# Node features through incidence, attention and graph convolution layers, sparse adjacency

A Trainium2 kernel in Tile, and a series of changes to it. Each change is traced through the code, then its result is given.

The kernel takes the nodes in tiles of up to 128 rows; `CHUNKS` has one entry per tile, 22 in all. In the first layer `stats_to` loads adjacency rows, counts signs and ranks columns group by group, and queues `search` jobs in `todo`, which `do_next` works off. `gathers_to` then fetches the adjacency parts and feature rows that `incidence` scales and pairs, and TensorE sums the pairs of each tile in PSUM while VectorE and ScalarE prepare the next tiles. Later parts gather the same listed rows for the graph layers, and a block under `tc.If(general > 0)` computes everything densely. Data dependencies between tiles give the waits, each tag has a fixed number of slots, and `tc.issue_after` adds ordering edges on one engine.

## The inputs

The reference program's inputs, by name, type and shape:

~~~text
x: float32 [2708, 512]
adj: float32 [2708, 2708]
L1_gnn_Wks: float32 [8, 512, 64]
L1_gnn_Wqs: float32 [8, 512, 64]
L1_gnn_Wvs: float32 [8, 512, 64]
L1_gnn_Wo: float32 [8, 64, 512]
L2_gnn_W1: float32 [512, 512]
L2_gnn_b1: float32 [512]
L2_gnn_W3: float32 [512, 512]
L2_gnn_b3: float32 [512]
L2_gnn_Wf: float32 [512, 512]
L2_gnn_bf: float32 [512]
L3_gnn_W: float32 [512, 512]
L3_gnn_b: float32 [512]
~~~

## The kernel

This version passes the check below. Parts that the changes do not touch are left out, as marked.

~~~python
from contextlib import ExitStack
from functools import partial
import concourse.bass as bass
import concourse.tile as tile
from concourse import mybir
from concourse.masks import make_identity
from concourse._compat import with_exitstack
FP = mybir.dt.float32
FR = mybir.dt.float32r
BF = mybir.dt.bfloat16
HF = mybir.dt.float16
U32 = mybir.dt.uint32
U8 = mybir.dt.uint8
I32 = mybir.dt.int32
AF = mybir.ActivationFunctionType
ALU = mybir.AluOpType
AX = mybir.AxisListType
PSUM = bass.MemoryType.PSUM
DRAM = bass.MemoryType.DRAM
P = 128
LN_EPS = 1e-5
NORM_EPS = 1e-12
MASK_SCALE = 1e16
SCORE_MAX = 1e8
SHIFT = 4096.0
UP = 1.0 + 2.0**-13
EPS12 = 2.0**-12
DENSE = 6
LEAD = 3
CHUNKS = (0, 10, 9, 8, 7, 7, 7, 7, 6, 6, 6, 6, 6, 6, 6, 5, 6, 5, 5, 5, 5, 2)
# ... lines 31 to 50 left out
):
    nc = tc.nc
    N, D = x.shape
    H, _, DK = wk_d.shape
    NT = (N + P - 1) // P
    NFULL = N // P
    TAIL = N - NFULL * P
    NCD = D // P
    BLK = 512
    NB = (N + BLK - 1) // BLK
    UNIT = 4
    assert N % UNIT == 0
    NCH = 8 * ((max(CHUNKS) + 7) // 8)
    NCA = max(CHUNKS)
    NCL = max(CHUNKS[LEAD:])
    def rows(t):
        return min(P, N - t * P)
    def dense_of(m):
        return 0 if m == NT - 1 else DENSE
    const = ctx.enter_context(tc.tile_pool(name="const", bufs=1))
    dram = ctx.enter_context(tc.tile_pool(name="dram", bufs=1, space=DRAM))
    ident = const.tile([P, P], FP, name="ident")
    make_identity(nc, ident)
    ones = const.tile([P, P], FP, name="ones")
    nc.gpsimd.memset(ones, 1.0)
    eps = const.tile([P, 1], FP, name="eps")
    nc.gpsimd.memset(eps, LN_EPS)
    x1 = [dram.tile([P, D], FP, name=f"x1_{t}") for t in range(NT)]
    x2 = [dram.tile([P, D], FP, name=f"x2_{t}") for t in range(NT)]
    hid = dram.tile([N + 1, D], FP, name="hid")
    hidr = dram.tile([N + 1 - DENSE * P, D], FP, name="hidr")
    y = dram.tile([N, D], FP, name="y")
    h0d = dram.tile([N + 1, D], FP, name="h0d")
    g1d = dram.tile([N + 1, D], FP, name="g1d")
    g2d = dram.tile([N + 1, D], FP, name="g2d")
    listed = [dram.tile([P, max(CHUNKS[m], 1), rows(m)], FP, name=f"lst_{m}") for m in range(NT)]
    nonzero = [
        dram.tile([P, dense_of(m) + CHUNKS[m], rows(m)], U8, name=f"nz_{m}") for m in range(NT)
    ]
    GROUP, QUAD = 3, P // 4
    NGROUP = (NT + GROUP - 1) // GROUP
    BEHIND = DENSE * P
    WIDE, LOW = (N - BEHIND) // 4, BEHIND // 2
    assert WIDE * 4 == N - BEHIND and WIDE < BLK and LOW * 2 == BEHIND
    cnt_b = dram.tile([NGROUP + 1, P, WIDE], BF, name="cnt_b")
    cnt_l = dram.tile([NGROUP + 1, P, LOW], BF, name="cnt_l")
    rank_b = dram.tile([NGROUP, GROUP, 4 * WIDE + 1], HF, name="rank_b")
    rank_l = dram.tile([1, N + 1], HF, name="rank_l")
    idx = const.tile([P, NT], U32, name="idx")
    BAD_NEG, BAD_MANY, BAD_BOUND = NT, 2 * NT, 3 * NT
    bad = const.tile([P, 3 * NT + 1], FP, name="bad")
    nc.gpsimd.memset(bad, 0.0)
    flag = const.tile([P, 1], I32, name="flag")
    idx_g = const.tile([P, NT, NCH], U32, name="idx_g")
    rdeg = const.tile([P, NT], FP, name="rdeg")
    ones_b = const.tile([P, 1], BF, name="ones_b")
    nc.gpsimd.memset(ones_b, 1.0)
    adj_units = bass.AP(adj_t.tensor, 0, [[UNIT, N * N // UNIT], [1, UNIT]])
    def span(t):
        return slice(t * P, t * P + rows(t))
    def project(acc, hT, n, w):
        for c in range(NCD):
            nc.tensor.matmul(
                acc[:n], hT[:, c, :n], w[:, c, :], start=(c == 0), stop=(c == NCD - 1)
            )
    def behind(dst, last):
        nc.vector.tensor_copy(dst, last)
    def load_w(pool, src, name, first=None):
        w = pool.tile([P, NCD, D], FP, name=name)
        if first:
            first(w)
        nc.sync.dma_start(out=w, in_=src.rearrange("(c p) k -> p c k", p=P))
        return w
    def norm(pool, xt, n, dst, func=AF.Identity):
        stats = pool.tile([P, nc.vector.BN_STATS_DIM], FP, name="stats")
        nc.vector.bn_stats(stats[:n], xt[:n])
        mv = pool.tile([P, nc.vector.BN_AGGR_DIM], FP, name="mv")
        nc.vector.bn_aggr(mv[:n], stats[:n])
        rstd = pool.tile([P, 1], FP, name="rstd")
        nc.scalar.activation(rstd[:n], mv[:n, 1:2], AF.Sqrt, bias=eps[:n])
        nc.vector.reciprocal(rstd[:n], rstd[:n])
        shift = pool.tile([P, 1], FP, name="shift")
        shifted = nc.vector.tensor_scalar(
            shift[:n], mv[:n, 0:1], rstd[:n], -1.0, op0=ALU.mult, op1=ALU.mult
        )
        return shifted.ins, nc.scalar.activation(
            dst[:n], xt[:n], func, scale=rstd[:n], bias=shift[:n]
        ).ins
    def transpose_relu(psum, hn, n, dst):
        pt = psum.tile([P, NCD, P], FP, name="pt")
        for c in range(NCD):
            nc.tensor.transpose(pt[:, c, :n], hn[:n, c * P : (c + 1) * P], ident[:n, :n])
        nc.scalar.activation(dst, pt[:, :, :n], AF.Relu)
# ... lines 144 to 155 left out
    def split_w(pool, raw, tag, first=None):
        w = [pool.tile([P, NCD, D], FR, name=f"{tag}{i}") for i in range(3)]
        for c in range(NCD):
            if first:
                first(w[0][:, c, :])
            split_b(*(part[:, c, :] for part in w), raw[:, c, :])
        return w
    short = ctx.enter_context(ExitStack())
    wset = short.enter_context(tc.tile_pool(name="wset", bufs=1))
    with tc.tile_pool(name="l0_slab", bufs=2) as slabs, tc.tile_pool(
        name="l0_h", bufs=1
    ) as hp, tc.tile_pool(name="l0_w", bufs=2) as wp, tc.tile_pool(
        name="l0_acc", bufs=2, space=PSUM
    ) as ps_acc, tc.tile_pool(name="l0_small", bufs=1, space=PSUM) as ps_small, tc.tile_pool(
        name="l0_list", bufs=3, space=PSUM
    ) as ps_list, tc.tile_pool(name="l0_tr", bufs=1, space=PSUM) as ps_tr, tc.tile_pool(
        name="l0_y", bufs=1, space=PSUM
    ) as ps_y:
        zero = wp.tile([1, D], FP, name="xt", bufs=3)
# ... lines 175 to 178 left out
        idx_a = hp.tile([P, NT, NCH], U32, name="idx_a")
        tops = hp.tile([P, NT, 8], FP, name="tops")
        at_top = hp.tile([P, NT, 8], U32, name="at_top")
        cnts, sums_sgn, ends, caps = (
            hp.tile([P, NT], FP, name=name) for name in ("cnts", "sums_sgn", "ends", "caps")
        )
        tiny = hp.tile([P, 1], FP, name="tiny")
# ... lines 186 to 193 left out
        def flags():
            score = wp.tile([P, NT, 2], FP, name="score", bufs=1)
# ... lines 196 to 203 left out
        counts = hp.tile([P, GROUP, QUAD], BF, name="counts")
# ... lines 205 to 207 left out
        ahead_of = hp.tile([P, P], FP, name="ahead_of")
# ... lines 209 to 211 left out
        place_i = hp.tile([P, NCH], I32, name="place_i")
        nc.gpsimd.iota(place_i, pattern=[[P, NCH]], base=1, channel_multiplier=1)
        places = hp.tile([P, NCH], FP, name="places")
        nc.vector.tensor_copy(places, place_i)
        pending, pending_c = [], []
        def in_slab():
            return slabs.tile([P, N], FP, name="ar", bufs=3).bitcast(HF)
        def count(masks):
            ms = list(masks)
            r, g = len(ms), NGROUP if ms[0] == 0 else ms[0] // GROUP
            for num, w, first, dst in ((2, LOW, 0, cnt_l), (4, WIDE, BEHIND, cnt_b)):
                bank = ps_list.tile([P, BLK], FP, name="list")
                for b in range(num):
                    c0 = first + b * w
                    for i, m in enumerate(ms):
                        n = rows(m)
                        nc.tensor.matmul(
                            bank[b * QUAD : (b + 1) * QUAD, :w],
                            counts[:n, m % GROUP, :],
                            masks[m][:n, c0 : c0 + w],
                            start=(i == 0),
                            stop=(i == r - 1),
                        )
                k = num * QUAD
                t = hp.tile([P, w], BF, name=f"counts{num}")
                nc.scalar.copy(t[:k], bank[:k, :w])
                pending_c.append(
                    lambda t=t, k=k, dst=dst: nc.sync.dma_start(out=dst[g, :k], in_=t[:k])
                )
            return t
        def degrees():
# ... lines 243 to 245 left out
            deg = ps_list.tile([P, NT], FP, name="list")
# ... lines 247 to 258 left out
        def load_counts(g, r, dst):
            for num, w, first, src in ((2, LOW, 0, cnt_l), (4, WIDE, BEHIND, cnt_b)):
                nc.sync.dma_start(
                    out=dst[:, first : first + num * w].rearrange("i (b w) -> i b w", b=num),
                    in_=src[g, : num * QUAD].rearrange("(b i) w -> i b w", b=num)[:r],
                )
        def rank_blocks(ms, last_block):
            wide = WIDE
            row_end = hp.tile([P, WIDE + 1], HF, name="rk")
            rk, end = row_end[:, :wide], row_end[:, wide : wide + 1]
            sums = wp.tile([P, 1], FP, name="sums")
            nc.vector.tensor_scalar(
                rk, last_block, 1.0, None, op0=ALU.min, op1=ALU.add, accum_out=sums
            )
            return partial(rank_rest, ms, row_end, sums)
        def rank_rest(ms, row_end, sums):
            wide = WIDE
            rk, end = row_end[:, :wide], row_end[:, wide : wide + 1]
            offs = wp.tile([P, 1], FP, name="offs")
            ahead = ps_list.tile([P, BLK], FP, name="list")
            nc.tensor.matmul(ahead[:, :1], ahead_of, sums, start=True, stop=True)
            nc.scalar.copy(offs, ahead[:, :1])
            nc.vector.tensor_tensor_scan(rk, rk, rk, offs[:, 0:1], ALU.add, ALU.max)
            nc.vector.tensor_scalar_add(end, row_end[:, wide - 1 : wide], 1.0)
            for b in range(4):
                w = wide + b // 3
                nc.sync.dma_start(
                    out=rank_b[ms[0] // GROUP, : len(ms), b * wide : b * wide + w],
                    in_=row_end[b * QUAD : b * QUAD + len(ms), :w],
                )
        def rank_rows(ms):
            both = in_slab()
            m = ms[-1]
            r = m % GROUP + 1
            first = dense_of(m) * P
# ... lines 294 to 306 left out
        def load_ranks(m):
            first = dense_of(m) * P
            num = N - first
            if first:
                ranks = slabs.tile([P, N + 1 - BEHIND], HF, name="ranks", bufs=2)
                q = m % GROUP
                row = rank_b[m // GROUP, q : q + 1, : num + 1]
            else:
                ranks, row = in_slab(), rank_l
            ranks = ranks[:, : num + 1]
            nc.sync.dma_start(out=ranks, in_=row.to_broadcast([P, num + 1]))
            ranks_of[m] = ranks
        def search(m):
# ... lines 320 to 324 left out
            want = wp.tile([P, NCH], FP, name="want")
            nc.vector.tensor_scalar(want, places, end, None, op0=ALU.min)
            for c0 in range(0, CHUNKS[m], 8):
                c = slice(c0, c0 + 8)
                at = wp.tile([P, 8], U32, name="found")
# ... lines 330 to 346 left out
        NGG = NT - DENSE
        h0 = {}
        def load_h0(ts):
            for t in ts:
                h0[t] = hp.tile([P, D], FP, name=f"h{t}")
                nc.sync.dma_start(out=h0[t][: rows(t)], in_=x[span(t)])
        def norm_h0(ts):
            for t in ts:
                n = rows(t)
                norm(wp, h0[t], n, h0[t], AF.Relu)
                nc.gpsimd.dma_start(out=h0d[span(t)], in_=h0[t][:n])
        wv = wset.tile([P, H, NCD, DK], FP, name="wa0")
        wo = wset.tile([P, NCD, D], FP, name="wa1")
        def load_values():
            nc.scalar.dma_start(
                out=wv.rearrange("p h c k -> p h (c k)"),
                in_=wv_d.rearrange("h (p c) k -> p h (c k)", c=NCD),
            )
            nc.scalar.dma_start(out=wo, in_=wo_d.rearrange("(c p) k -> p c k", p=P))
        def value_weights():
            wvo = hp.tile([P, NCD, D], FP, name="wvo")
            wvt = wset.tile([P, NCD, D], FP, name="wa2")
            for r in range(NCD):
                pt = ps_tr.tile([P, NCD, P], FP, name="pt")
# ... lines 371 to 377 left out
            for r in range(NCD):
                acc = ps_y.tile([P, D], FP, name="yacc")
# ... lines 380 to 383 left out
        def load_scores(last):
            for i, src in enumerate((wq_d, wk_d)):
                wqk = wset.tile([P, NCD, D], FP, name=f"wa{i}")
                wqk = wqk.rearrange("p c k -> p (c k)")
                behind(wqk[:1, :1], last)
                nc.sync.dma_start(
                    out=wqk, in_=src.rearrange("h (a b) k -> (h a) (b k)", a=P // H)
                )
                scores.append(wqk)
        def score_bound(last):
            sq = hp.tile([P, 2], FP, name="sq")
# ... lines 395 to 397 left out
            tot = ps_small.tile([P, P], FP, name="rb")
# ... lines 399 to 405 left out
        FIRST = list(range(LEAD, LEAD + GROUP))
        ZERO = list(range(LEAD))
        LATE = FIRST + ZERO[1:]
        masks, row, slab = {}, {}, {}
        def load_slab(m):
            n = rows(m)
            if m in slab:
                return
            slab[m] = slabs.tile([P, N], FP, name="ar", bufs=3)
            nc.sync.dma_start(out=slab[m][:n], in_=adj[m * P : m * P + n])
        def count_signs(m):
            sgn = slabs.tile([P, N], BF, name="sgn", bufs=GROUP)
            nc.scalar.activation(sgn, slab[m], AF.Sign, accum_out=sums_sgn[:, m : m + 1])
            nc.scalar.activation(sgn, sgn, AF.Relu, accum_out=cnts[:, m : m + 1])
        def row_norm(m):
# ... lines 421 to 423 left out
            if m in LATE:
                cnt = sum_sgn = wp.tile([P, 1], FP, name="sum_sgn", bufs=4)
            rn, deg = (wp.tile([P, 1], FP, name=name, bufs=10) for name in ("rn", "deg"))
            sgn = slabs.tile([P, N], BF, name="sgn", bufs=GROUP)
# ... lines 428 to 435 left out
        def row_sum(m):
# ... lines 437 to 439 left out
            rsum = wp.tile([P, 1], FP, name="rsum")
# ... lines 441 to 445 left out
        def attended(m):
            n = rows(m)
            cols = slice(m * P, m * P + n)
            ar = slab.pop(m)
            nc.vector.tensor_max(ar[:n, cols], ar[:n, cols], ident[:n, :n])
            nc.vector.max(tops[:n, m, :], ar[:n])
            nc.vector.max_index(at_top[:n, m, :], tops[:n, m, :], ar[:n])
        gathers, gather_slot = {}, [0]
        def gather_adj(m):
            n, num = rows(m), CHUNKS[m]
            for c0 in range(0, num, NCL):
                k = min(NCL, num - c0)
                ac = slabs.tile([P, NCL, P], FP, name="ac", bufs=3)
# ... lines 459 to 471 left out
        def gather_rows(m):
            gs = []
            for c in range(CHUNKS[m]):
                g = hp.tile([P, D], FP, name=f"h{DENSE + gather_slot[0] % NGG}")
# ... lines 476 to 494 left out
        def load_block(m, ts):
            n, k = rows(m), rows(ts[0])
            at = slabs.tile([P, PIECE0, P], FP, name="at", bufs=3)
            nc.sync.dma_start(
                out=at[:k, : len(ts), :n],
                in_=adj_t[
                    ts[0] * P : ts[0] * P + k * len(ts), m * P : m * P + n
                ].rearrange("(t p) m -> p t m", p=k),
            )
            return at, k
        def incidence(m):
            n = rows(m)
            rn = row[m][0]
            rb = ps_small.tile([P, P], FP, name="rb")
            nc.tensor.matmul(
                rb[:, :n], rn[:n].to_broadcast([n, P]), ident[:n, :n], start=True, stop=True
            )
            def add_head(inc, a, k, num):
                nc.vector.scalar_tensor_tensor(
                    inc,
                    a,
                    0.0,
                    rb[:k, :n].unsqueeze(1).to_broadcast([k, num, n]),
                    op0=ALU.is_gt,
                    op1=ALU.mult,
                )
                nc.vector.tensor_tensor(inc, inc, a, ALU.add)
            pairs = []
            if m >= LEAD:
                pieces = [tiles_d] if dense_of(m) else []
            else:
                pieces = in_order if m + 1 < LEAD else dense_last
            for ts in pieces:
                at, k = blocks.pop(m) if m in blocks else load_block(m, ts)
                d = (slice(0, k), slice(0, len(ts)), slice(0, n))
                inc = slabs.tile([P, PIECE0, P], FP, name="inc", bufs=3)
                add_head(inc[d], at[d], k, len(ts))
                pairs += [(inc[:k, i, :n], h0[t][:k]) for i, t in enumerate(ts)]
            if m >= LEAD:
                ac, gs = gathers.pop(m)
                pending.append(lambda: nc.sync.dma_start(out=listed[m], in_=ac))
                inc = slabs.tile([P, NCL, P], FP, name="incl")[:, : CHUNKS[m], :n]
                add_head(inc, ac, P, CHUNKS[m])
                nc.vector.tensor_tensor(
                    ac[:1, 0, :1], ac[:1, 0, :1], inc[:1, 0, :1], ALU.min
                )
                pairs += [(inc[:, c, :], g) for c, g in enumerate(gs)]
            return pairs
        order_n = ZERO[:1] + FIRST + ZERO[1:] + list(range(LEAD + GROUP, NT))
        normed, near, far = [0], [LEAD], [LEAD]
        listable = set()
        todo, first_of_sum = [], [None]
        def do_next(num=1):
            if num and todo[num:] and todo[num].func is rank_rest:
                num += 1
            for job in todo[:num]:
                if job.func is search and job.args[0] not in ranks_of:
                    load_ranks(job.args[0])
                if job.func is rank_rest:
                    with tc.issue_after(first_of_sum[0]):
                        job()
                else:
                    job()
                if job.func is search:
                    listable.add(job.args[0])
            del todo[:num]
            for job in todo[:2]:
                if job.func is not search:
                    break
                if job.args[0] not in ranks_of:
                    load_ranks(job.args[0])
        def stats_to(m):
            while normed[0] <= order_n.index(m):
                t = order_n[normed[0]]
                do_next()
                load_slab(t)
                if normed[0] + 1 < NT:
                    load_slab(order_n[normed[0] + 1])
                row_norm(t)
                row_sum(t)
                if t == 0 or t % GROUP == GROUP - 1 or t >= NT - 2:
                    last_block = count(masks)
                    if t not in ZERO:
                        if dense_of(t):
                            rest = rank_blocks(list(masks), last_block)
                            if t == FIRST[-1]:
                                rest()
                            else:
                                todo.append(rest)
                        else:
                            flush_counts()
                            todo.append(partial(rank_rows, list(masks)))
                        todo.extend(partial(search, k) for k in masks)
                        do_next(0)
                    masks.clear()
                if t in LATE:
                    slab.pop(t)
                else:
                    attended(t)
                normed[0] += 1
        def gathers_to(m):
            while near[0] <= min(m + 1, NT - 1) and near[0] in listable:
                gather_adj(near[0])
                near[0] += 1
            while far[0] <= min(m, near[0] - 1):
                gather_rows(far[0])
                far[0] += 1
        last_yo = [None]
        def after(m, hn):
            n = rows(m)
            if hn is not None:
                hTs[m] = wp.tile([P, NCD, P], FP, name="hT")
                transpose_relu(ps_tr, hn, n, hTs[m][:, :, :n])
                return
            hT = hTs.pop(m)
            yacc = ps_y.tile([P, D], FP, name="yacc")
            project(yacc, hT, n, wvo)
            yo = wp.tile([P, D], FP, name="yo")
            last_yo[0] = nc.scalar.copy(yo[:n], yacc[:n]).ins
            pending.append(
                lambda: nc.sync.dma_start(out=y[m * P : m * P + n], in_=yo[:n])
            )
        def load_x(m):
            n = rows(m)
            xs[m] = wp.tile([P, D], FP, name="xt", bufs=3)
            nc.sync.dma_start(out=xs[m][:n], in_=x[m * P : m * P + n])
        def store(m, xt):
            n = rows(m)
            pending.append(lambda: nc.sync.dma_start(out=x1[m][:n], in_=xt[:n]))
        def flush_counts():
            for issue in pending_c:
                issue()
            pending_c.clear()
        def flush():
            flush_counts()
            for issue in pending:
                issue()
            pending.clear()
# ... lines 633 to 640 left out
        norm_h0(range(4))
        incs, hns, xs, hTs = {0: incidence(0)}, {}, {}, {}
        stats_to(FIRST[0])
        wvo = value_weights()
        norm_h0(range(4, 10))
        stats_to(FIRST[1])
        norm_h0(range(10, 16))
        stats_to(FIRST[2])
        norm_h0(range(16, NT))
        gathers_to(LEAD)
        load_x(0)
        for m in range(NT):
            n = rows(m)
            if m + 1 < NT:
                load_x(m + 1)
            if m + 2 < NT and m + 2 >= LEAD and dense_of(m + 2):
                blocks[m + 2] = load_block(m + 2, tiles_d)
            flush()
            acc = ps_acc.tile([P, D], FP, name="acc")
            pairs = incs.pop(m)
            for i, (a, g) in enumerate(pairs):
                product = nc.tensor.matmul(
                    acc[:n], a, g, start=(i == 0), stop=(i == len(pairs) - 1)
                )
                first_of_sum[0] = first_of_sum[0] if i else product.ins
                if i + 1 == min(DENSE, len(pairs)) and LEAD <= m + 1 < NT:
                    with tc.issue_after(product.ins):
                        incs[m + 1] = incidence(m + 1)
            if m + 1 < LEAD:
                stats_to(m + 1)
                incs[m + 1] = incidence(m + 1)
            if m > 1:
                with tc.issue_after(first_of_sum[0]):
                    after(m - 2, None)
            if m:
                after(m - 1, hns.pop(m - 1))
# ... lines 677 to 680 left out
            hns[m] = wp.tile([P, D], FP, name="hn")
            last_v, last_s = norm(wp, xt, n, hns[m])
            store(m, xt)
            if normed[0] == NT:
                do_next(2 if NT - 8 < m < NT - 4 else 1)
            stats_to(min(2 * m + 6, m + 8, NT - 1))
            gathers_to(m + 2)
            if m == NT - 4:
                degrees()
            for i, t in enumerate(LATE):
                if m == (NT - 8 + i if i < 2 else NT - 6 + i):
                    load_slab(t)
                if i < 2 and m == NT - 7 + i:
                    with tc.issue_after(last_v), tc.issue_after(last_s):
                        count_signs(t)
                        attended(t)
                if i == 2 and m == NT - 3:
                    with tc.issue_after(last_s):
                        count_signs(t)
            if m + 8 == NT + 1:
                todo.append(partial(rank_rows, list(range(1, LEAD))))
                todo.extend(partial(search, k) for k in range(1, LEAD))
            if m == NT // 2:
                load_scores(xt[:1, :1])
# ... lines 705 to 729 left out
    wsetb = short.enter_context(tc.tile_pool(name="wsetb", bufs=1))
    gq = short.enter_context(tc.tile_pool(name="gq", bufs=1))
    gp = short.enter_context(tc.tile_pool(name="g", bufs=1))
    ap = short.enter_context(tc.tile_pool(name="ap", bufs=2))
    wp = short.enter_context(tc.tile_pool(name="wp", bufs=2))
    ps_a = short.enter_context(tc.tile_pool(name="ps_a", bufs=2, space=PSUM))
    ps_t = short.enter_context(tc.tile_pool(name="ps_t", bufs=2, space=PSUM))
    ps_p = short.enter_context(tc.tile_pool(name="ps_p", bufs=1, space=PSUM))
    NGG = 8
    NSLOT = NT - 2
# ... lines 740 to 743 left out
    x3_last = dram.tile([P, D], FP, name="x3_last")
    idx_h = gp.tile([P, NT, NCA], U32, name="idx_h")
    NMARK = DENSE + NCA
    gather_slot = [0]
    def gathered():
        name = f"gg{gather_slot[0] % NGG}"
        gather_slot[0] += 1
        return gp.tile([P, D], FP, name=name)
    def sum_banks(dst, main, mixed, n):
        nc.scalar.activation(dst[:n], main[:n], AF.Copy, scale=1.0 - EPS12)
        nc.vector.scalar_tensor_tensor(
            dst[:n], mixed[:n], EPS12, dst[:n], op0=ALU.mult, op1=ALU.add
        )
    def sum_banks_scaled(dst, main, mixed, n):
        nc.scalar.activation(dst[:n], main[:n], AF.Copy, scale=SHIFT - 1.0)
        nc.vector.tensor_tensor(dst[:n], mixed[:n], dst[:n], ALU.add)
    def relu_parts(v, n):
        pt = ps_t.tile([P, NCD, P], FP, name="pt")
        for c in range(NCD):
            nc.tensor.transpose(pt[:, c, :n], v[:n, c * P : (c + 1) * P], ident[:n, :n])
        hi, lo, s = (
            wp.tile([P, NCD, P], FR, name=f"v_{part}") for part in ("hi", "lo", "s")
# ... lines 766 to 775 left out
    def project3(parts, n, w, pool=None, names=("main", "mixed")):
        hi, lo, s = parts
        whi, wlo, ws = w
        main, mixed = ((pool or ps_p).tile([P, D], FP, name=name) for name in names)
# ... lines 780 to 793 left out
    PIECE = 3
# ... lines 795 to 798 left out
    def load_piece(m, ts):
        n, k = rows(m), rows(ts[0])
        raw = ap.tile([P, PIECE, P], FP, name="raw", bufs=3)
# ... lines 802 to 808 left out
    def load_listed(m):
        ac = ap.tile([P, NCA, P], FP, name="ac")[:, : CHUNKS[m], : rows(m)]
        nc.sync.dma_start(out=ac, in_=listed[m])
        return ac
    def gather(m, gd, gs=None, index=idx_g):
        gs = gs or [gathered() for _ in range(CHUNKS[m])]
        for c in range(CHUNKS[m]):
# ... lines 816 to 822 left out
    def aggregate(m, parts, shifted, gd, marked):
        n = rows(m)
        whole, num = dense_of(m), CHUNKS[m]
        if marked:
            nz = ap.tile([P, NMARK, P], U8, name="nz", bufs=3)
            def mark(i, a):
                k, ts = a.shape[:2]
                nc.scalar.activation(nz[:k, i : i + ts, :n], a, AF.Sign)
        main = ps_a.tile([P, D], FP, name="agg") if dense_of(m) else None
        mixed = ps_a.tile([P, D], FP, name="aggs")
# ... lines 833 to 838 left out
        def whole_part(first_part, last_part):
            for ts in dense if dense_of(m) else []:
                gs = [parts(t) for t in ts]
                raw, k = load_piece(m, ts)
                hi, lo, s = (
                    ap.tile([P, PIECE, P], FR, name=f"a_{part}") for part in ("hi", "lo", "s")
# ... lines 845 to 898 left out
    def aggregated(m, parts, shifted, gd, bias, marked=False):
        n = rows(m)
        u = wp.tile([P, D], FP, name="u")
# ... lines 902 to 910 left out
    def g_parts(t):
        return [gq.tile([P, D], FR, name=f"g{part}{t}") for part in ("hi", "lo", "s")]
    def load_bias(src, name):
        row = wsetb.tile([P, D], FP, name=name)
        nc.sync.dma_start(out=row, in_=src.unsqueeze(0).to_broadcast([P, D]))
        return row
# ... lines 917 to 919 left out
    AHEAD = 9
    order_1 = list(range(DENSE, NT)) + list(range(DENSE))
    def fetch(t):
        n = rows(t)
        i = order_1.index(t) % AHEAD
        xs[t] = gp.tile([P, D], FP, name=f"slot{i}")
        nc.sync.dma_start(out=xs[t][:n], in_=x1[t][:n])
        ys[t] = gp.tile([P, D], FP, name=f"slot{AHEAD + i}")
# ... lines 928 to 933 left out
    def first_product(t):
# ... lines 935 to 945 left out
        go = wp.tile([P, D], FP, name="go")
# ... lines 947 to 950 left out
    def first_parts(t):
        if t not in g1p:
            go = first_product(t)
            g1p[t] = g_parts(t)
            split_b(*g1p[t], go, EPS12)
        return g1p[t]
# ... lines 957 to 960 left out
    for m in order_m:
# ... lines 962 to 967 left out
        go = wp.tile([P, D], FP, name="go")
# ... lines 969 to 973 left out
    def second_product(t):
        if t not in g2:
            n = rows(t)
            g2[t] = gp.tile([P, D], FP, name=f"slot{t % NSLOT}")
            nc.sync.dma_start(out=g2[t][:n], in_=g2d[span(t)])
        return g2[t]
    def second_parts(t):
        if t not in g2p:
            go = second_product(t)
            g2p[t] = g_parts(t)
            split_b(*g2p[t], go, EPS12)
        return g2p[t]
    def split_h(hi, ht, n):
        nc.scalar.copy(hi[:n], ht[:n])
        lo = ht[:n].bitcast(FR)
        nc.vector.tensor_tensor(lo, ht[:n], hi[:n].bitcast(FP), ALU.subtract)
        return hi[:n], lo
    halves = {}
    def hidden(t):
        if t not in halves:
            n = rows(t)
            ht = gq.tile([P, D], FP, name=f"glo{t}")
            nc.sync.dma_start(out=ht[:n], in_=hid[span(t)])
            halves[t] = split_h(gq.tile([P, D], FR, name=f"ghi{t}"), ht, n)
        return halves[t]
    def room():
        quad = wset.tile([P, NCD, D], FP, name="wr")
# ... lines 1001 to 1004 left out
        for t in range(1, DENSE):
            yield gq.tile([P, D], FP, name=f"gs{t}")
        i = 0
        while True:
            quad = wset.tile([P, NCD, D], FP, name=f"wa{i % 3}")
# ... lines 1010 to 1015 left out
    def part_room():
        name = ("v_hi", "v_lo", "v_s")[part_slot[0] % 3]
        part_slot[0] += 1
        return wp.tile([P, NCD, P], FR, name=name).rearrange("p c k -> p (c k)")
    FULL = (0, 1, 2, 3)
    listed_h, marks, banks = {}, {}, {}
    def gather_h(m):
        whole, num = dense_of(m), CHUNKS[m]
        nz = marks[m] = ap.tile([P, NMARK, P], U8, name="nz", bufs=3)
        nc.sync.dma_start(out=nz[:, : whole + num, : rows(m)], in_=nonzero[m])
        gd, index = (hidr, idx_h) if whole else (hid, idx_g)
        listed_h[m] = gather(m, gd, [next(places_h) for _ in range(num)], index)
    def bank_h(m):
        if m not in banks:
            banks[m] = ps_a.tile([P, D], FP, name=("agg", "aggs")[len(opened) % 2])
            opened.append(m)
        return banks[m]
    opened, tallies = [], {}
    def add_h(m, a, b, total):
        i = tallies[m] = tallies.get(m, 0) + 1
        nc.tensor.matmul(
            bank_h(m)[: rows(m)], a, b, start=(i == 1), stop=(i == total)
        )
    def products_of(m):
        return 2 * (dense_of(m) + CHUNKS[m])
    def whole_h(m, t0=0, t1=DENSE):
        n = rows(m)
        t1 = min(t1, dense_of(m))
        for ts in (range(t, min(t + PIECE, t1)) for t in range(t0, t1, PIECE)):
            mask = ap.tile([P, PIECE, P], FR, name="a_hi" if t1 - t0 > 1 else "a_s")
# ... lines 1046 to 1051 left out
    def listed_products(m):
        n = rows(m)
        whole, num = dense_of(m), CHUNKS[m]
        mask = ap.tile([P, NCA, P], FR, name="ac")[:, :num, :n]
# ... lines 1056 to 1062 left out
    def finish_h(m):
        n = rows(m)
        if m == NFULL:
            xo = wp.tile([P, D], FP, name="go")
# ... lines 1067 to 1074 left out
    def load_full():
        for i, t0 in enumerate(range(DENSE, NT, NCD)):
            pool, name = ((wsetb, "wb0"), (wsetb, "wb1"), (wsetb, "wb2"), (wset, "wr"))[i]
            quad = pool.tile([P, NCD, D], FP, name=name)
            for t in range(t0, min(t0 + NCD, NT)):
                nc.sync.dma_start(out=quad[: rows(t), t - t0, :], in_=hid[span(t)])
                full_h[t] = quad[:, t - t0, :]
    def full_steps():
# ... lines 1083 to 1085 left out
        ):
            banks[m] = pool.tile([P, D], FP, name=name)
        slot = 0
        for ts in dense + others:
            k = rows(ts[0])
            pairs = []
            for t in ts:
                if t < DENSE:
                    pairs.append(hidden(t))
                else:
                    hi = gq.tile([P, D], FR, name=f"gs{1 + slot % (DENSE - 1)}")
                    slot += 1
                    pairs.append(split_h(hi, full_h[t], k))
            for j, m in enumerate(FULL):
                n = rows(m)
                raw, _ = load_piece(m, ts)
                mask = ap.tile([P, PIECE, P], FR, name="a_lo")[:k, : len(ts), :n]
# ... lines 1103 to 1112 left out
    FIRST = 2
    for m in order_2:
# ... lines 1115 to 1126 left out
        z = wp.tile([P, D], FP, name="u")
# ... lines 1128 to 1130 left out
        if m == NFULL:
            xt = wp.tile([P, D], FP, name="u")
        else:
            place = {order_2[-1]: "gs0", NSLOT: f"slot{order_2[-1]}"}.get(m, f"slot{m}")
            xt = x3[m] = (gq if place == "gs0" else gp).tile([P, D], FP, name=place)
# ... lines 1136 to 1141 left out
        go = wp.tile([P, D], FP, name="go")
# ... lines 1143 to 1148 left out
        elif m == order_2[-1]:
            hi, lo = (gq.tile([P, D], FR, name=f"g{part}{m}") for part in ("hi", "lo"))
# ... lines 1151 to 1154 left out
    AHEAD = 3
# ... lines 1156 to 1159 left out
    for i, m in enumerate(order_3):
# ... lines 1161 to 1172 left out
        if i == 1:
            some = wp.tile([P, 1], FP, name="some", bufs=1)
            nc.vector.tensor_reduce(some, bad, AX.X, ALU.add)
            tot = ps_t.tile([P, 1], FP, name="pt")
# ... lines 1177 to 1183 left out
    x3 = [dram.tile([P, D], FP, name=f"x3_{t}") for t in range(NT)]
    with tc.If(general > 0):
        with tc.tile_pool(name="l0_g", bufs=2) as gp, tc.tile_pool(
            name="l0_gh", bufs=1
        ) as hp, tc.tile_pool(name="l0_gps", bufs=2, space=PSUM) as ps:
            hs = []
            for t in range(NT):
                n = rows(t)
                xt = gp.tile([P, D], FP, name="xt")
                nc.sync.dma_start(out=xt[:n], in_=x[t * P : t * P + n])
                h = hp.tile([P, D], FP, name=f"h{t}")
                norm(gp, xt, n, h, AF.Relu)
                hs.append(h)
            for m in range(NT):
                n = rows(m)
                cols = slice(m * P, m * P + n)
                ar = gp.tile([P, N], FP, name="ar")
                nc.sync.dma_start(out=ar[:n], in_=adj[cols])
                pos = gp.tile([P, N], FP, name="pos", bufs=1)
                nc.vector.tensor_scalar(pos[:n], ar[:n], 0.0, None, op0=ALU.is_gt)
                rsum, cnt, rn = (
                    gp.tile([P, 1], FP, name=name) for name in ("rsum", "cnt", "rn")
# ... lines 1206 to 1211 left out
                dg = gp.tile([P, P], FP, name="dg")
                nc.vector.tensor_scalar(dg[:n, :n], ident[:n, :n], rn[:n], None, op0=ALU.mult)
                rb = ps.tile([P, P], FP, name="rb")
# ... lines 1215 to 1219 left out
                acc = ps.tile([P, D], FP, name="acc")
                for t in range(NT):
                    k = rows(t)
                    at = gp.tile([P, P], FP, name="at", bufs=4)
                    nc.sync.dma_start(out=at[:k, :n], in_=adj_t[t * P : t * P + k, cols])
                    inc = gp.tile([P, P], FP, name="inc")
# ... lines 1226 to 1232 left out
                xt = gp.tile([P, D], FP, name="xt")
# ... lines 1234 to 1238 left out
        with tc.tile_pool(name="l1_qkv", bufs=1) as qkvp:
            qT = qkvp.tile([P, NCD, N], FP, name="qT")
            kT = qkvp.tile([P, NCD, N], FP, name="kT")
            v = qkvp.tile([P, NT, D], FP, name="v")
            wo = load_w(qkvp, wo_d, "wo")
            qk_scale = float(DK) ** -0.5
            with tc.tile_pool(name="l1_pw", bufs=1) as pwp, tc.tile_pool(
                name="l1_ph", bufs=2
            ) as php, tc.tile_pool(name="l1_px", bufs=3) as pxp, tc.tile_pool(
                name="l1_pps", bufs=2, space=PSUM
            ) as ps_tr, tc.tile_pool(name="l1_pacc", bufs=4, space=PSUM) as ps_acc:
                wq, wk, wv = (
                    pwp.tile([P, NCD, D], FP, name=name) for name in ("wq", "wk", "wv")
# ... lines 1252 to 1258 left out
                for b in range(NB):
                    c0 = b * BLK
                    nb = min(BLK, N - c0)
                    hT = php.tile([P, NCD, BLK], FP, name="hT")
                    tiles = range(c0 // P, (c0 + nb + P - 1) // P)
                    for t in tiles:
                        n = rows(t)
                        o = t * P - c0
                        xt = pxp.tile([P, D], FP, name="xt")
                        nc.sync.dma_start(out=xt[:n], in_=x1[t][:n])
                        hn = pxp.tile([P, D], FP, name="hn")
                        norm(pxp, xt, n, hn)
                        transpose_relu(ps_tr, hn, n, hT[:, :, o : o + n])
                    for dst, w, scale in ((kT, wk, None), (qT, wq, qk_scale)):
                        for oc in range(NCD):
                            acc = ps_acc.tile([P, BLK], FP, name="acc")
# ... lines 1275 to 1286 left out
                    for t in tiles:
                        n = rows(t)
                        acc = ps_acc.tile([P, D], FP, name="acc")
                        project(acc, hT[:, :, t * P - c0 : t * P - c0 + n], n, wv)
                        nc.any.tensor_copy(v[:n, t, :], acc[:n])
            with tc.tile_pool(name="l1_bias", bufs=2) as bp, tc.tile_pool(
                name="l1_p", bufs=2
            ) as pp, tc.tile_pool(name="l1_pT", bufs=3) as ptp, tc.tile_pool(
                name="l1_x", bufs=1
            ) as xp, tc.tile_pool(name="l1_st", bufs=4) as stp, tc.tile_pool(
                name="l1_s", bufs=2, space=PSUM
            ) as ps_s, tc.tile_pool(name="l1_t", bufs=2, space=PSUM) as ps_t, tc.tile_pool(
                name="l1_o", bufs=1, space=PSUM
            ) as ps_o, tc.tile_pool(name="l1_y", bufs=1, space=PSUM) as ps_y:
                SW = 2 * BLK
                for m in range(NT):
                    n = rows(m)
                    cols = slice(m * P, m * P + n)
                    bias = bp.tile([P, N], FP, name="bias")
# ... lines 1306 to 1310 left out
                    sums = stp.tile([P, H], FP, name="sums")
                    acc_o = ps_o.tile([P, D], FP, name="acc_o")
                    for h in range(H):
                        oc, r0 = divmod(h * DK, P)
                        p = pp.tile([P, N], FP, name="p")
                        for s0 in range(0, N, SW):
                            sw = min(SW, N - s0)
                            s = ps_s.tile([P, SW], FP, name="s")
# ... lines 1319 to 1330 left out
                        nmax = stp.tile([P, 1], FP, name="nmax")
# ... lines 1332 to 1336 left out
                        for t0 in range(0, NT, 4):
                            ts = range(t0, min(t0 + 4, NT))
                            pt = ps_t.tile([P, 4, P], FP, name="pt")
                            pT = ptp.tile([P, 4, P], FP, name="pT")
# ... lines 1341 to 1360 left out
                    rs = stp.tile([P, H], FP, name="rs")
                    nc.vector.reciprocal(rs[:n], sums[:n])
                    o = xp.tile([P, D], FP, name="o")
# ... lines 1364 to 1369 left out
                    po = ps_y.tile([P, NCD, P], FP, name="y")
# ... lines 1371 to 1374 left out
                    oT = xp.tile([P, NCD, P], FP, name="oT")
                    nc.scalar.copy(oT[:, :, :n], po[:, :, :n])
                    yp = ps_y.tile([P, D], FP, name="y")
                    project(yp, oT, n, wo)
                    yo = xp.tile([P, D], FP, name="yo", bufs=2)
                    nc.vector.tensor_copy(yo[:n], yp[:n])
                    nc.sync.dma_start(out=y[cols], in_=yo[:n])
        with ExitStack() as gen:
            atp = gen.enter_context(tc.tile_pool(name="at", bufs=2))
            wp = gen.enter_context(tc.tile_pool(name="wp", bufs=3))
            hp = gen.enter_context(tc.tile_pool(name="hp", bufs=2))
            cntp = gen.enter_context(tc.tile_pool(name="cntp", bufs=1))
            ps_a = gen.enter_context(tc.tile_pool(name="ps_a", bufs=1, space=PSUM))
            ps_p = gen.enter_context(tc.tile_pool(name="ps_p", bufs=2, space=PSUM))
            l2 = gen.enter_context(ExitStack())
            gp = l2.enter_context(tc.tile_pool(name="g", bufs=2))
            wts = l2.enter_context(tc.tile_pool(name="wts", bufs=1))
# ... lines 1392 to 1395 left out
            b1, b3 = (wts.tile([P, NCD], FP, name=name) for name in ("b1", "b3"))
            nc.sync.dma_start(out=b1, in_=b1_d.rearrange("(c p) -> p c", p=P))
            nc.sync.dma_start(out=b3, in_=b3_d.rearrange("(c p) -> p c", p=P))
            bf, bl = (wts.tile([P, D], FP, name=name) for name in ("bf", "bl"))
            nc.sync.dma_start(out=bf, in_=bf_d.unsqueeze(0).to_broadcast([P, D]))
            nc.sync.dma_start(out=bl, in_=b_d.unsqueeze(0).to_broadcast([P, D]))
            degp = cntp.tile([P, NT, NB], FP, name="degp")
            nc.gpsimd.memset(degp, 0.0)
            GRP = 3
# ... lines 1405 to 1407 left out
            def adj_blocks(c0, nb):
                for g in groups:
                    a = atp.tile([P, GRP, BLK], FP, name="a")
# ... lines 1411 to 1423 left out
            def node_tiles(c0, nb):
                return range(c0 // P, (c0 + nb + P - 1) // P)
            def norm_project(xt, n, wmat, dst, bias=None):
                hn = wp.tile([P, D], FP, name="hn")
                norm(wp, xt, n, hn)
                hT = hp.tile([P, NCD, P], FP, name="hTt")
                transpose_relu(ps_p, hn, n, hT[:, :, :n])
                acc = ps_p.tile([P, D], FP, name="pj")
# ... lines 1432 to 1436 left out
            def aggregate_relu(g, bias, c0, nb, block, count):
                accs = [ps_a.tile([P, BLK], FP, name=f"agg{c}") for c in range(NCD)]
                for t, k, a in adj_blocks(c0, nb):
                    if count:
                        nz = wp.tile([P, BLK], FP, name="nz", bufs=2)
# ... lines 1442 to 1458 left out
                hT = hp.tile([P, NCD, BLK], FP, name="hT")
# ... lines 1460 to 1464 left out
            g1 = gp.tile([P, NT, D], FP, name="g")
            for t in range(NT):
                n = rows(t)
                xt = wp.tile([P, D], FP, name="xt")
                nc.sync.dma_start(out=xt[:n], in_=x1[t][:n])
                yt = wp.tile([P, D], FP, name="z")
                nc.sync.dma_start(out=yt[:n], in_=y[t * P : t * P + n])
                xo = wp.tile([P, D], FP, name="xo", bufs=4)
# ... lines 1473 to 1475 left out
            g2 = gp.tile([P, NT, D], FP, name="g")
            for block in range(NB):
# ... lines 1478 to 1480 left out
                for t in node_tiles(c0, nb):
                    n = rows(t)
                    acc = ps_p.tile([P, D], FP, name="pj")
                    project(acc, hT[:, :, t * P - c0 : t * P - c0 + n], n, w3)
                    nc.vector.tensor_copy(g2[:n, t, :], acc[:n])
            for block in range(NB):
# ... lines 1487 to 1490 left out
                for t in node_tiles(c0, nb):
                    n = rows(t)
                    xt = wp.tile([P, D], FP, name="xt")
                    nc.sync.dma_start(out=xt[:n], in_=x2[t][:n])
                    acc = ps_p.tile([P, D], FP, name="pj")
                    project(acc, hT[:, :, t * P - c0 : t * P - c0 + n], n, wf)
                    z = wp.tile([P, D], FP, name="z")
                    nc.vector.tensor_add(z[:n], acc[:n], bf[:n])
                    nc.scalar.activation(z[:n], z[:n], AF.Tanh)
                    xo = wp.tile([P, D], FP, name="xo", bufs=4)
# ... lines 1501 to 1503 left out
                for t, xo in xs.items():
                    n = rows(t)
                    ht = wp.tile([P, D], FP, name="z")
# ... lines 1507 to 1509 left out
            halves = gen.enter_context(tc.tile_pool(name="halves", bufs=1))
            hi = halves.tile([P, NT, D], FR, name="hi")
            lo = halves.tile([P, NT, D], FR, name="lo")
            for t in range(NT):
                n = rows(t)
                ht = wp.tile([P, D], FP, name="z")
# ... lines 1516 to 1520 left out
            rdeg = cntp.tile([P, NT], FP, name="rdeg_g")
            nc.vector.tensor_reduce(rdeg, degp, AX.X, ALU.add)
            nc.vector.reciprocal(rdeg, rdeg)
            for block in range(NB):
# ... lines 1525 to 1527 left out
                accs = {t: ps_a.tile([P, D], FP, name=f"agg{t - nodes[0]}") for t in nodes}
                xs = {}
                for t in nodes:
                    xs[t] = wp.tile([P, D], FP, name="x3t", bufs=4)
                    nc.sync.dma_start(out=xs[t][: rows(t)], in_=x3[t][: rows(t)])
                for t, k, a in adj_blocks(c0, nb):
                    nz = wp.tile([P, BLK], FR, name="mask", bufs=2)
# ... lines 1535 to 1545 left out
                for m in nodes:
                    n = rows(m)
                    xo = wp.tile([P, D], FP, name="xo", bufs=4)
# ... lines 1549 to 1552 left out
_INS = [
# ... lines 1554 to 1557 left out
def kernel(**inputs):
# ... lines 1559 to 1569 left out
    for name in _INS:
        a = _np.ascontiguousarray(given[name])
        arrays[f"in_{name}_dram"] = a
        args.append(nc.dram_tensor(f"in_{name}_dram", a.shape, _mybir.dt.from_np(a.dtype), kind="ExternalInput").ap())
    shape, dtype = given["x"].shape, _np.dtype("float32")
    args.append(nc.dram_tensor("out_0_dram", shape, _mybir.dt.from_np(dtype), kind="ExternalOutput").ap())
# ... lines 1576 to 1580 left out
~~~

## The check

Each version is built for the chip and then run in the instruction-level simulator with its race detector on. The run must end, and the outputs must be finite and agree with the reference within bounds. A version can fail by a data race (a PSUM bank conflict among them), a semaphore race, a deadlock, NaN or inf, wrong values, a read of memory that it has not written, or a refusal by the build. The simulator fills memory that was never written with NaN and refuses most reads of bytes that still belong to an earlier tile. Tile gives a tile its slot at its first write; tiles of one tag take their slots in the order in which the code first writes them, while other ready work may be reordered; a deadlock over slots is found when the kernel is built.

## Change 1, to the kernel above

~~~diff
--- before.py
+++ after.py
@@ -550,11 +550,7 @@
             for job in todo[:num]:
                 if job.func is search and job.args[0] not in ranks_of:
                     load_ranks(job.args[0])
-                if job.func is rank_rest:
-                    with tc.issue_after(first_of_sum[0]):
-                        job()
-                else:
-                    job()
+                job()
                 if job.func is search:
                     listable.add(job.args[0])
             del todo[:num]
~~~

The change removes the `tc.issue_after(first_of_sum[0])` block around `rank_rest` in `do_next`, so every job is called the same way. Two things are to be checked: whether the slots of the `list` tag in `ps_list` can still be released in the order of their first writes, and whether the dependencies through `sums`, `offs` and `row_end` order `rank_rest` without that edge.

The tag `list` has three slots. `count` writes two of its tiles, each read by `nc.scalar.copy(t[:k], bank[:k, :w])`, and `rank_rest` writes one, `ahead`, read by `nc.scalar.copy(offs, ahead[:, :1])`. For tiles 6 to 8 the first writes are two banks at `t == 8`, then `ahead` in the `do_next` of `t == 9`, then two banks at `t == 11`. Each reader stands right behind its writer and needs no later `list` tile, so the slots come free in that order. The removed edge bore only on the matmul into `ahead`; taking an edge away closes no circle.

`sums`, filled through `accum_out=sums`, is an operand of that matmul. Its column goes to `offs`, `offs[:, 0:1]` enters the scan, the scan's last column gives `end`, and four DMAs read `row_end`. Every link reads a tracked tile, so each gets a wait, also between the VectorE steps, where the Trainium skill's VectorE page says that issue order alone is unsafe. A matmul of a sum supplies none of these operands. `rest()` for `FIRST[-1]` runs without the edge already.

Verdict: it passes the check.

Result: the version passed the check.

## Change 2, on top of change 1

~~~diff
--- before.py
+++ after.py
@@ -554,11 +554,8 @@
                 if job.func is search:
                     listable.add(job.args[0])
             del todo[:num]
-            for job in todo[:2]:
-                if job.func is not search:
-                    break
-                if job.args[0] not in ranks_of:
-                    load_ranks(job.args[0])
+            if todo and todo[0].func is search and todo[0].args[0] not in ranks_of:
+                load_ranks(todo[0].args[0])
         def stats_to(m):
             while normed[0] <= order_n.index(m):
                 t = order_n[normed[0]]
~~~

The change makes the prefetch at the end of `do_next` call `load_ranks` for at most the first queued `search` instead of the first two. Two things are to be checked: whether every `search` finds its entry in `ranks_of` when it runs, and whether the later first writes of `ranks` and `ar` tiles still get slots in an order that lets earlier holders be released.

The loop over `todo[:num]` begins with `if job.func is search and job.args[0] not in ranks_of:` and calls `load_ranks` before `job()`. At `m == 14` the job is `search(18)` and the prefetch loads tile 19. At `m == 15` two jobs run, and tile 20 is loaded between `search(19)` and `search(20)`. So every search has its entry. A later load from `rank_b` for these groups still stands behind the `rank_rest` DMAs into it, and as the Trainium skill's DMA page requires, the tracked dependency waits for their completion.

`ranks` has two slots, and a tile holds one from its load to its search. Loads and searches both follow the order of `todo`, so tile 20 takes the slot of tile 18, whose search is already written; no load waits for a later reader. `load_ranks` uses an `ar` slot only where `dense_of(m)` is 0, for tile 21. After the `do_next` of `m == 15` the head of `todo` is `rank_rows`, at which the earlier prefetch also stopped. Tile 21 is loaded in the job loop at `m == 16`, so the order of `ar` first writes is unchanged.

Verdict: it passes the check.

Result: the version passed the check.

## Change 3, on top of change 2

~~~diff
--- before.py
+++ after.py
@@ -266,15 +266,10 @@
             wide = WIDE
             row_end = hp.tile([P, WIDE + 1], HF, name="rk")
             rk, end = row_end[:, :wide], row_end[:, wide : wide + 1]
-            sums = wp.tile([P, 1], FP, name="sums")
+            sums, offs = (wp.tile([P, 1], FP, name=name) for name in ("sums", "offs"))
             nc.vector.tensor_scalar(
                 rk, last_block, 1.0, None, op0=ALU.min, op1=ALU.add, accum_out=sums
             )
-            return partial(rank_rest, ms, row_end, sums)
-        def rank_rest(ms, row_end, sums):
-            wide = WIDE
-            rk, end = row_end[:, :wide], row_end[:, wide : wide + 1]
-            offs = wp.tile([P, 1], FP, name="offs")
             ahead = ps_list.tile([P, BLK], FP, name="list")
             nc.tensor.matmul(ahead[:, :1], ahead_of, sums, start=True, stop=True)
             nc.scalar.copy(offs, ahead[:, :1])
@@ -543,10 +538,8 @@
         order_n = ZERO[:1] + FIRST + ZERO[1:] + list(range(LEAD + GROUP, NT))
         normed, near, far = [0], [LEAD], [LEAD]
         listable = set()
-        todo, first_of_sum = [], [None]
+        todo = []
         def do_next(num=1):
-            if num and todo[num:] and todo[num].func is rank_rest:
-                num += 1
             for job in todo[:num]:
                 if job.func is search and job.args[0] not in ranks_of:
                     load_ranks(job.args[0])
@@ -569,11 +562,7 @@
                     last_block = count(masks)
                     if t not in ZERO:
                         if dense_of(t):
-                            rest = rank_blocks(list(masks), last_block)
-                            if t == FIRST[-1]:
-                                rest()
-                            else:
-                                todo.append(rest)
+                            rank_blocks(list(masks), last_block)
                         else:
                             flush_counts()
                             todo.append(partial(rank_rows, list(masks)))
@@ -649,21 +638,20 @@
             if m + 2 < NT and m + 2 >= LEAD and dense_of(m + 2):
                 blocks[m + 2] = load_block(m + 2, tiles_d)
             flush()
+            if LEAD <= m + 1 < NT:
+                incs[m + 1] = incidence(m + 1)
             acc = ps_acc.tile([P, D], FP, name="acc")
             pairs = incs.pop(m)
             for i, (a, g) in enumerate(pairs):
                 product = nc.tensor.matmul(
                     acc[:n], a, g, start=(i == 0), stop=(i == len(pairs) - 1)
                 )
-                first_of_sum[0] = first_of_sum[0] if i else product.ins
-                if i + 1 == min(DENSE, len(pairs)) and LEAD <= m + 1 < NT:
-                    with tc.issue_after(product.ins):
-                        incs[m + 1] = incidence(m + 1)
+                first_of_sum = first_of_sum if i else product.ins
             if m + 1 < LEAD:
                 stats_to(m + 1)
                 incs[m + 1] = incidence(m + 1)
             if m > 1:
-                with tc.issue_after(first_of_sum[0]):
+                with tc.issue_after(first_of_sum):
                     after(m - 2, None)
             if m:
                 after(m - 1, hns.pop(m - 1))
@@ -675,7 +663,7 @@
             last_v, last_s = norm(wp, xt, n, hns[m])
             store(m, xt)
             if normed[0] == NT:
-                do_next(2 if NT - 8 < m < NT - 4 else 1)
+                do_next(2 if NT - 8 < m < NT - 5 else 1)
             stats_to(min(2 * m + 6, m + 8, NT - 1))
             gathers_to(m + 2)
             if m == NT - 4:
~~~

The change merges `rank_rest` into `rank_blocks`, builds `incidence(m + 1)` before the matmuls of sum `m`, makes `first_of_sum` a plain variable, and shortens the two-job range. Two things are to be checked: whether the `inc`, `incl` and `rb` slots can be released with `incidence(m + 1)` written first, and whether the job schedule makes each tile listable before `incidence` pops its gathers.

From `LEAD` on, `incidence(m + 1)` writes one `rb`, one `incl` and, where `dense_of` is not 0, one `inc`; their slots are 1, 2 and 3. The `incl` of `m + 1` takes the slot of `m - 1`, whose matmuls are already written, while tile `m` keeps the other. An `inc` slot comes back through matmuls of sums up to `m`, which read only their own pairs. `rb` waits for the `add_head` calls of tile `m`. Every wait leads to a lower tile, so ready matmuls of sum `m` can always go ahead.

`todo` now holds no `rank_rest` job; `rank_blocks` writes `rank_b` before the group's searches are queued. Searches 15, 16 and 17 run at `t` 18, 19 and 20, and search 18 at `m == 13`. Then come 19 at 14, 20 with `rank_rows` at 15, 21 with the second `rank_rows` at 16, tile 1 at 17 and tile 2 at 18. `gathers_to(m + 2)` wants tile `m + 3`: 16 at `m == 13`, 21 at `m == 18`, all searched. No search stands in a later iteration than in the version it starts from. At `m == 15` `rank_rows` and the prefetch of tile 21 now take `ar` slots before `load_slab(4)`, which stands behind `count_signs(3)` and `attended(3)`, the readers of tile 3's slab; at `m == 16` `search(21)` stands before the second `rank_rows`.

Verdict: it passes the check.

Result: the version passed the check.

## Change 4, on top of change 2

~~~diff
--- before.py
+++ after.py
@@ -550,7 +550,11 @@
             for job in todo[:num]:
                 if job.func is search and job.args[0] not in ranks_of:
                     load_ranks(job.args[0])
-                job()
+                if job.func is rank_rest:
+                    with tc.issue_after(first_of_sum[0]):
+                        job()
+                else:
+                    job()
                 if job.func is search:
                     listable.add(job.args[0])
             del todo[:num]
~~~

The change puts the call of a `rank_rest` job in `do_next` inside `tc.issue_after(first_of_sum[0])`, leaving other jobs called directly. Two things are to be checked: whether `first_of_sum[0]` holds an instruction whenever `do_next` takes a `rank_rest` job, and whether the added edge leaves the matmul into `ahead` free of a cycle with the slots of the `list` tag.

`first_of_sum` starts as `[None]` and is set by the first matmul of every sum. The group of tiles 3 to 5 calls `rest()` directly before the loop over `m`, outside `do_next`. The first queued `rank_rest` is appended at `t == 8`, inside `stats_to(8)` of `m == 1`, and is taken at `t == 9` in `m == 2`. The later ones are taken at `m` 4, 7, 10 and 13. Each `do_next` there stands behind the matmul loop of its own iteration, so the list holds that sum's first product.

Inside the block only the matmul into `ahead` runs on TensorE, so one edge is added, to a product written earlier. That product needs `acc`, its `inc` piece and its node rows. The open tiles of the group are `row_end` and `sums`, and the next first write of the single `rk` slot is in the following `rank_blocks`, so the product waits for neither. The `list` banks before `ahead` are released by their own `nc.scalar.copy`, and no later `list` tile feeds the product. The edge points backward and no path returns.

Verdict: it passes the check.

Result: the version passed the check.

## Change 5, on top of change 2

~~~diff
--- before.py
+++ after.py
@@ -266,7 +266,7 @@
             wide = WIDE
             row_end = hp.tile([P, WIDE + 1], HF, name="rk")
             rk, end = row_end[:, :wide], row_end[:, wide : wide + 1]
-            sums = wp.tile([P, 1], FP, name="sums")
+            sums, offs = (wp.tile([P, 1], FP, name=name) for name in ("sums", "offs"))
             nc.vector.tensor_scalar(
                 rk, last_block, 1.0, None, op0=ALU.min, op1=ALU.add, accum_out=sums
             )
@@ -543,10 +543,8 @@
         order_n = ZERO[:1] + FIRST + ZERO[1:] + list(range(LEAD + GROUP, NT))
         normed, near, far = [0], [LEAD], [LEAD]
         listable = set()
-        todo, first_of_sum = [], [None]
+        todo = []
         def do_next(num=1):
-            if num and todo[num:] and todo[num].func is rank_rest:
-                num += 1
             for job in todo[:num]:
                 if job.func is search and job.args[0] not in ranks_of:
                     load_ranks(job.args[0])
@@ -569,11 +567,7 @@
                     last_block = count(masks)
                     if t not in ZERO:
                         if dense_of(t):
-                            rest = rank_blocks(list(masks), last_block)
-                            if t == FIRST[-1]:
-                                rest()
-                            else:
-                                todo.append(rest)
+                            rank_blocks(list(masks), last_block)
                         else:
                             flush_counts()
                             todo.append(partial(rank_rows, list(masks)))
@@ -649,21 +643,20 @@
             if m + 2 < NT and m + 2 >= LEAD and dense_of(m + 2):
                 blocks[m + 2] = load_block(m + 2, tiles_d)
             flush()
+            if LEAD <= m + 1 < NT:
+                incs[m + 1] = incidence(m + 1)
             acc = ps_acc.tile([P, D], FP, name="acc")
             pairs = incs.pop(m)
             for i, (a, g) in enumerate(pairs):
                 product = nc.tensor.matmul(
                     acc[:n], a, g, start=(i == 0), stop=(i == len(pairs) - 1)
                 )
-                first_of_sum[0] = first_of_sum[0] if i else product.ins
-                if i + 1 == min(DENSE, len(pairs)) and LEAD <= m + 1 < NT:
-                    with tc.issue_after(product.ins):
-                        incs[m + 1] = incidence(m + 1)
+                first_of_sum = first_of_sum if i else product.ins
             if m + 1 < LEAD:
                 stats_to(m + 1)
                 incs[m + 1] = incidence(m + 1)
             if m > 1:
-                with tc.issue_after(first_of_sum[0]):
+                with tc.issue_after(first_of_sum):
                     after(m - 2, None)
             if m:
                 after(m - 1, hns.pop(m - 1))
@@ -675,7 +668,7 @@
             last_v, last_s = norm(wp, xt, n, hns[m])
             store(m, xt)
             if normed[0] == NT:
-                do_next(2 if NT - 8 < m < NT - 4 else 1)
+                do_next(2 if NT - 8 < m < NT - 5 else 1)
             stats_to(min(2 * m + 6, m + 8, NT - 1))
             gathers_to(m + 2)
             if m == NT - 4:
~~~

The change allocates `offs` in `rank_blocks`, calls `rank_blocks` without using its return value, moves `incidence(m + 1)` ahead of the sum's matmuls, and shortens the two-job range. Two things are to be checked: whether the `inc` and `incl` slots can be released with `incidence(m + 1)` written first, and whether each group's rows of `rank_b` are written before `load_ranks` reads them.

From `LEAD` on, `incidence(m + 1)` writes one `incl` of two slots and at most one `inc` of three. The `incl` slot it takes belonged to tile `m - 1`, whose matmuls are already written, and `inc` slots come back through sums up to `m`, which read only their own pairs. The first place holds.

`rank_blocks` still ends with `return partial(rank_rest, ms, row_end, sums)`. The four DMAs into `rank_b[ms[0] // GROUP, ...]` stand inside `rank_rest`. The call is now a bare `rank_blocks(list(masks), last_block)`, which drops the partial, so neither the scan nor a DMA of `rank_rest` is ever traced.

The first group shows it. At `t == 5` searches 3, 4 and 5 enter `todo`, and `do_next(0)` finds a search at the head and calls `load_ranks(3)`. That broadcasts `rank_b[1, 0:1]`, all `4 * WIDE + 1` columns. The `rank_rows` jobs are queued only from `m == 13` on, so nothing has written this row. The whole read returns the fill of untouched memory, which is NaN; `search(3)` would rank by values that the kernel never wrote.

Verdict: it produces NaN or inf.

Result: the version produced NaN or inf.

~~~text
NonfiniteError: rank_b_165 has 248448 nan elements, 100%
~~~
